# A change to a kernel

A Trainium2 kernel in raw Bass. Each change is traced through the code before it is run; then its result is given, and at the end why.

## The kernel

This version passes the check below. Parts that the changes do not touch are left out, as marked.

~~~python
import concourse.bass as bass
from concourse import mybir
from contextlib import ExitStack
F32 = mybir.dt.float32
F32R = mybir.dt.float32r
ALU = mybir.AluOpType
ACT = mybir.ActivationFunctionType
AX = mybir.AxisListType
P = 128
B, NQ, NK, D = 2, 1024, 2048, 512
KC = D // P
DFF = 4 * D
FC = DFF // P
H0, HD0 = 16, 32
H1, HD1 = 8, 64
S = 64
PP = 64
TB = 512
RT = TB // P
QB = NQ // TB
KB = NK // TB
KT = NK // P
EPS = 1e-5
VECTORS = [("ln_q_g", KC), ("ln_q_b", KC), ("ln_kv_g", KC), ("ln_kv_b", KC), ("bo", KC), ("b1", FC), ("b2", KC),
           ("g1", KC), ("beta1", KC), ("g2", KC), ("beta2", KC), ("b_in", KC), ("bq", KC), ("bk", KC), ("bv", KC),
           ("b_o", KC), ("b_prog", KC)]
COL = {}
for _name, _n in VECTORS:
    COL[_name] = sum(n for _, n in COL.values()) if COL else 0
    COL[_name] = (COL[_name], _n)
NCOLS = sum(n for _, n in VECTORS)
class Ctx:
    last = None
    def __init__(self, nc, phase):
        self.nc, self.phase, self.stack = nc, phase, ExitStack()
        self.sems, self.sem_stack = [], ExitStack()
    def __enter__(self):
        self.before = Ctx.last
        return self
    def __exit__(self, *a):
        if self.before:
            self.before[1].close()
        Ctx.last = (self.sems, self.sem_stack)
        return self.stack.__exit__(*a)
    def sb(self, name, shape, dt=F32):
        return self.stack.enter_context(self.nc.sbuf_tensor(f"{self.phase}_{name}", shape, dt))
    def bank(self, name, n=1):
        return self.stack.enter_context(self.nc.psum_tensor(f"{self.phase}_{name}", [P, n * TB], F32))
    def sem(self, name):
        self.sems.append(self.sem_stack.enter_context(self.nc.semaphore(f"{self.phase}_{name}")))
        return self.sems[-1]
    def clear_last(self, pool):
        if self.before:
            for sem in self.before[0]:
                pool.sem_clear(sem)
def wait(eng, sem, value):
    if not isinstance(value, int) or value > 0:
        eng.wait_ge(sem, value)
def wait_apart(eng, sem, value, passed):
    wait(eng, sem, value)
    if not isinstance(value, int):
        eng.sem_inc(passed, 1)
def each(eng, n, body):
    body(0)
    if n > 2:
        with eng.Fori(1, n - 1) as i:
            body(i)
    if n > 1:
        body(n - 1)
def is_last(i, n):
    return isinstance(i, int) and i == n - 1
def split3(pairs_a, pairs_b):
    return [(pairs_a[0], pairs_b[0]), (pairs_a[0], pairs_b[1]), (pairs_a[1], pairs_b[0])]
class Kept:
    def __init__(self, nc, stack):
        def sb(name, shape, dt=F32):
            return stack.enter_context(nc.sbuf_tensor(f"kept_{name}", shape, dt))
        self.ident = sb("ident", [P, P])
        self.ones = sb("ones", [P, P])
        self.halfpow = sb("halfpow", [P, RT])
# ... lines 81 to 86 left out
    def col(self, name, j, n=1):
        first = COL[name][0] + j
# ... lines 89 to 96 left out
        probs = c.sb("probs", [PP, B, NK])
        total = c.sb("total", [PP, B])
        mod_ps = c.bank("mod_ps")
        summed, multiplied, mod_done = c.sem("summed"), c.sem("multiplied"), c.sem("mod_done")
        with nc.Block() as block:
            @block.sync
            def _(sp):
                sp.dma_start(K.cols[:, :], A["cols"]).then_inc(loaded, 16)
                sp.dma_start(wprog[:, :], A["wprogT"]).then_inc(loaded, 16)
                sp.dma_start(probs[:, :, :], A["probsT"].rearrange("b p n -> p b n")).then_inc(probs_loaded, 16)
            @block.vector
            def _(dve):
                dve.wait_ge(loaded, 32)
                dve.tensor_scalar(K.half_b1[:, :], K.col("b1", 0, FC), 0.5, None, ALU.mult)
                dve.wait_ge(probs_loaded, 16)
                for b in range(B):
                    dve.tensor_reduce(total[:, b:b + 1], probs[:, b, :], AX.X, ALU.add).then_inc(summed, 1)
                dve.wait_ge(multiplied, KC)
                for m in range(KC):
                    dve.tensor_scalar(K.mod[:, m, :], mod_ps[:, m * B:(m + 1) * B], 1.0 / NK, K.col("b_prog", m),
                                      ALU.mult, ALU.add).then_inc(mod_done, 1)
            @block.tensor
            def _(pe):
                pe.wait_ge(loaded, 32)
                pe.wait_ge(summed, B)
                for m in range(KC):
                    pe.matmul(mod_ps[:, m * B:(m + 1) * B], wprog[:, m * P:(m + 1) * P], total[:, :],
                              start=True, stop=True).then_inc(multiplied, 1)
            @block.gpsimd
            def _(pool):
                c.clear_last(pool)
                pool.memset(K.ident[:, :], 0.0).then_inc(cleared, 1)
                pool.memset(K.ones[:, :], 1.0)
                pool.memset(K.halfpow[:, :], -0.5)
                pool.wait_ge(cleared, 1)
                pool.affine_select(out=K.ident[:, :], in_=K.ident[:, :], compare_op=ALU.not_equal, fill=1.0,
                                   base=0, pattern=[[-1, P]], channel_multiplier=1).then_inc(made, 1)
class Weight:
    def __init__(self, name, src, gain, beta, extra, biascol):
        self.name, self.src, self.gain, self.beta, self.extra, self.biascol = name, src, gain, beta, extra, biascol
def normalize_and_project(nc, phase, K, rows, nblocks, row_weights, col_weights):
    weights = [w for w, *_ in row_weights] + [w for w, *_ in col_weights]
    NW = len(weights)
# ... lines 140 to 154 stand in the diff
        rstd = c.sb("rstd", [P, RT])
        out_rows = c.sb("out_rows", [P, RING, D])
        out_hi = c.sb("out_hi", [P, RING, TB], F32R)
        out_lo = c.sb("out_lo", [P, RING, TB], F32R)
        turned = [c.bank(f"turned{i}") for i in range(2)]
        acc = [c.bank(f"acc{i}") for i in range(RING)]
        beta_ps = c.bank("beta_ps")
        w_rounded, w_split, beta_done, bias_kept = (
            c.sem(x) for x in ("w_rounded", "w_split", "beta_done", "bias_kept"))
        w_loaded = [c.sem(f"w_loaded{i}") for i in range(2)]
        x_loaded, stats_done, aggregated, eps_done, rstd_done, norm_done = (
            c.sem(x) for x in ("x_loaded", "stats_done", "aggregated", "eps_done", "rstd_done", "norm_done"))
        turned_done, hi_done, lo_done = (c.sem(x) for x in ("turned_done", "hi_done", "lo_done"))
        acc_done = c.sem("acc_done")
        passed = c.sem("passed")
        rows_ready, hi_ready, lo_ready = c.sem("rows_ready"), c.sem("hi_ready"), c.sem("lo_ready")
        rows_stored = [c.sem(f"rows_stored{i}") for i in range(RING)]
        cols_stored = [c.sem(f"cols_stored{i}") for i in range(RING)]
# ... lines 173 to 198 stand in the diff
                    sp.wait_ge(cols_stored[slot], 32 * (NM // RING) * nblocks)
            @block.gpsimd
            def _(pool):
                c.clear_last(pool)
                def body(i):
                    wait(pool, norm_done, RT * i)
                    wait_apart(pool, aggregated, RT * i + RT, passed)
                    pool.tensor_scalar(var_eps[:, :], mv[:, :, 1], EPS, None, ALU.add).then_inc(eps_done, 1)
                    pool.wait_ge(eps_done, i + 1)
                    pool.tensor_tensor(rstd[:, :], var_eps[:, :], K.halfpow[:, :], ALU.pow).then_inc(rstd_done, 1)
# ... lines 209 to 215 stand in the diff
                        dve.tensor_scalar(w_hi[n][:, kc, :], w_raw[:, n % 2, kc, :], gain, None,
                                          ALU.mult).then_inc(w_rounded, 1)
                    for kc in range(KC):
                        gain = K.col(w.gain, kc)
                        dve.wait_ge(w_rounded, KC * n + kc + 1)
# ... lines 221 to 228 stand in the diff
                    else:
                        dve.tensor_tensor(kept, beta_ps[:, KC * n:KC * n + KC],
                                          K.col(w.extra, 0, KC), ALU.add).then_inc(bias_kept, 1)
                def norm(i):
                    dve.wait_ge(x_loaded, 16 * i + 16)
                    for rt in range(RT):
                        dve.bn_stats(stats[:, rt, :], x_in[:, rt, :]).then_inc(stats_done, 1)
                    for rt in range(RT):
                        wait_apart(dve, stats_done, RT * i + rt + 1, passed)
                        dve.bn_aggr(mv[:, rt, :], stats[:, rt, :]).then_inc(aggregated, 1)
                    dve.wait_ge(rstd_done, i + 1)
                    wait(dve, turned_done, KC * i)
                    for rt in range(RT):
# ... lines 242 to 256 stand in the diff
                        dve.scalar_tensor_tensor(out=out_lo[:, k % RING, :], in0=acc[(NR + k) % RING][:, :],
# ... lines 258 to 295 stand in the diff
                            pe.wait_ge(lo_done, KC * i + kc - 1)
                        else:
                            wait(pe, lo_done, KC * i + kc - 1)
                        for rt in range(RT):
# ... lines 300 to 307 stand in the diff
                                pe.wait_ge(rows_ready, NR * i + back + 1)
                            else:
                                pe.wait_ge(lo_ready, NM * i + back - NR + 1)
                        else:
                            wait(pe, lo_ready, NM * i + g - RING + 1)
# ... lines 313 to 329 stand in the diff
        self.pe_units = pe_units
        self.nh = P // hd
        self.scale = hd ** -0.5
LAYER0 = Layer(H0, HD0, [(97, [(0, "hi"), (32, "lo"), (64, "hi")], [(0, "hi"), (32, "hi"), (64, "lo")], 96)], 96, 4, (4, 8, 13, 14))
LAYER1 = Layer(H1, HD1, [(128, [(0, "hi"), (64, "hi")], [(0, "hi"), (64, "lo")], None),
                         (96, [(0, "lo")], [(0, "hi")], 64)], 128, 4, ())
def attention(nc, phase, K, layer, k, q, v, out, qblocks, v_bias):
    NH, HD, QPS, NBUF = layer.nh, layer.hd, len(qblocks), layer.bufs
    BODY = B * QPS
    NM = NH * RT * KB
    RING = 3
    SHIFT = 3 - NM % RING
    R = NM + SHIFT
    S_UNIT = 3
    CHUNKS = 4
    FINISH = range(S_UNIT + 2, S_UNIT + CHUNKS + 4)
    SHIFT_UNIT = KT - 2
    share = [4 if u in FINISH else 5 for u in range(SHIFT_UNIT)] + [0, 0]
    m_upto = [NM * sum(share[:u]) // sum(share) for u in range(KT + 1)]
    NBLK = KC * BODY
    NLOAD = sum(len(kp) + len(qp) for _, kp, qp, _ in layer.stacks)
    QC = QPS * TB
    parts = {"hi": 0, "lo": 1}
    WIDTH = NH * TB
    POOLED = [u for u in range(KT) if u not in layer.pe_units]
    NA = len(POOLED) - 1
    with Ctx(nc, phase) as c:
        k_st = [c.sb(f"k_stack{n}", [rows, B, NH, NK], F32R) for n, (rows, *_) in enumerate(layer.stacks)]
        q_st = [c.sb(f"q_stack{n}", [rows, B, NH, QC], F32R) for n, (rows, *_) in enumerate(layer.stacks)]
        v_sb = c.sb("v", [P, B, KT, P])
        probs = c.sb("probs", [P, NBUF, WIDTH])
        sums = c.sb("sums", [P, 2, WIDTH])
        maxima = c.sb("maxima", [P, NH * RT, KB])
        top = c.sb("top", [P, NH * RT])
        top_row = c.sb("top_row", [NH * RT, P], F32R)
        sums_kept = c.sb("sums_kept", [P, TB])
        outs_kept = c.sb("outs_kept", [P, TB])
        recip = c.sb("recip", [P, TB])
        normed = c.sb("normed", [P, TB])
        out_hi = c.sb("out_hi", [P, 2, TB], F32R)
        out_lo = c.sb("out_lo", [P, 2, TB], F32R)
        work = c.bank("work", 3 + RING)
        scores = [work[:, TB * i:TB * (i + 1)] for i in (0, 1, 2, 1)]
# ... lines 373 to 391 left out
        def uses(n):
            if is_last(n, NBLK):
# ... lines 394 to 403 left out
        with nc.Block() as block:
            @block.sync
            def _(sp):
                def load(g, b):
                    for n, (rows, kp, qp, _) in enumerate(layer.stacks):
                        for first, part in kp:
                            src = k[parts[part]][:, g, b * KB:(b + 1) * KB, :].rearrange("(h p) n t -> p h (n t)", p=HD)
                            sp.dma_start(k_st[n][first:first + HD, b].bitcast(F32), src).then_inc(set_loaded[b], 16)
                        for first, part in qp:
                            q0 = b * QB + qblocks[0]
                            src = q[parts[part]][:, g, q0:q0 + QPS, :].rearrange("(h p) n t -> p h (n t)", p=HD)
                            sp.dma_start(q_st[n][first:first + HD, b].bitcast(F32), src).then_inc(set_loaded[b], 16)
                    for n in range(KB):
                        src = v[b * KB + n, :, :, :].rearrange("p t (g d) -> g p t d", g=KC)[g, :, :, :]
                        sp.dma_start(v_sb[:, b, n * RT:(n + 1) * RT, :], src).then_inc(v_loaded[b], 16)
                def shift(j, at):
# ... lines 420 to 422 left out
                    for h in range(NH):
                        sp.dma_start(dst[:, h, :].bitcast(F32).rearrange("o (t c) -> o t c", t=RT),
                                     top_row[h * RT:(h + 1) * RT, :].bitcast(F32)).then_inc(shift_loaded, 16)
# ... lines 426 to 435 left out
                def body(g):
                    for j in range(BODY):
                        n = g * BODY + j
                        b, qb = place(j)
                        first = isinstance(g, int) and g == 0
                        if qb == 0 and b == 0 and not first:
                            sp.wait_ge(pv_done, KT * n)
                            load(g, B - 1)
                        if qb == 0 and b > 0 and not is_last(g, KC):
                            sp.wait_ge(pv_done, KT * n)
                            load(g + 1, b - 1)
                        if j > 0:
                            store(n - 1, j - 1, g)
                        elif not first:
                            store(n - 1, BODY - 1, g - 1)
                        if not is_last(n, NBLK):
                            at = use(n, NM)[0]
                            shift((j + 1) % BODY, at)
                each(sp, KC, body)
# ... lines 455 to 458 left out
            def _(act):
                def keep_outs(n):
                    act.wait_ge(pv_done, KT * (n + 1))
                    wait(act, out_normed, n)
                    act.activation(outs_kept[:, :], outs[:, :], ACT.Copy).then_inc(outs_read, 1)
                def keep_sums(n):
                    act.wait_ge(sums_done, n + 1)
                    wait(act, recip_done, CHUNKS * n)
                    act.activation(sums_kept[:, :], sum_ps[:, :], ACT.Copy).then_inc(sums_read, 1)
                def body(g):
                    for j in range(BODY):
                        n = g * BODY + j
                        for u in range(KT):
                            U = KT * n + u
                            if not (isinstance(n, int) and n == 0):
                                if u == 1:
                                    keep_outs(n - 1)
                                elif u == S_UNIT + 1:
                                    keep_sums(n - 1)
                            for h in range(NH):
                                act.wait_ge(scores_ready, NH * U + h + 1)
                                if h == 0:
                                    wait(act, pv_done, U - NBUF + 1)
                                    added = pooled_upto(n, u - NBUF)
                                    if added is not None:
                                        wait(act, pooled, added)
                                act.activation(probs[:, (KT * j + u) % NBUF, h * TB:(h + 1) * TB],
                                               scores[(NH * u + h) % 4], ACT.Exp, scale=layer.scale).then_inc(probs_ready, 1)
                each(act, KC, body)
# ... lines 488 to 490 left out
            def _(pool):
                c.clear_last(pool)
                rows, shift_row = layer.stacks[-1][0], layer.stacks[-1][3]
                if rows > shift_row + 1:
                    pool.memset(k_st[-1][shift_row:rows].bitcast(F32), 0.0)
                    pool.memset(q_st[-1][shift_row:rows].bitcast(F32), 0.0).then_inc(cleared, 1)
                    pool.wait_ge(cleared, 1)
                pool.memset(k_st[-1][shift_row:shift_row + 1].bitcast(F32), -1.0).then_inc(ready, 1)
                def body(g):
                    for j in range(BODY):
                        n = g * BODY + j
                        acc = sums[:, j % 2, :]
                        for i in range(1, NA + 1):
                            u = POOLED[i]
                            pool.wait_ge(probs_ready, NH * (KT * n + u + 1))
                            if i == 1:
                                wait(pool, sums_done, n - 1)
                                old = probs[:, (KT * j + POOLED[0]) % NBUF, :]
                            else:
                                pool.wait_ge(pooled, NA * n + i - 1)
                                old = acc
                            pool.tensor_tensor(acc, old, probs[:, (KT * j + u) % NBUF, :], ALU.add).then_inc(pooled, 1)
                each(pool, KC, body)
            @block.vector
            def _(dve):
# ... lines 516 to 519 left out
                def take_shift(n, at, slot):
                    dve.wait_ge(small_full, at + SHIFT)
                    wait(dve, shift_loaded, 16 * NH * n)
                    dve.tensor_copy(top_row[:, :], small[slot][0:NH * RT, 0:P]).then_inc(small_free, SHIFT)
# ... lines 524 to 526 left out
                def finish(g, j, step):
                    n, jj = g * BODY + j, j % 2
                    bias = v_bias[:, bass.ds(g, 1)]
                    if step < CHUNKS:
                        cols = slice(step * TB // CHUNKS, (step + 1) * TB // CHUNKS)
                        if step == 0:
                            dve.wait_ge(sums_read, n + 1)
                            wait(dve, out_normed, n)
                        dve.reciprocal(recip[:, cols], sums_kept[:, cols]).then_inc(recip_done, 1)
                    elif step == CHUNKS:
# ... lines 537 to 540 left out
                        wait(dve, out_stored[jj], 32 * (g * (BODY // 2) + j // 2))
                        dve.tensor_scalar(out_hi[:, jj, :], normed[:, :], bias, None, ALU.add).then_inc(out_rounded, 1)
                    else:
                        dve.wait_ge(out_rounded, n + 1)
                        dve.scalar_tensor_tensor(out=out_lo[:, jj, :], in0=normed[:, :], scalar=bias,
                                                 in1=out_hi[:, jj, :].bitcast(F32), op0=ALU.add,
                                                 op1=ALU.subtract).then_inc(out_ready, 1)
# ... lines 548 to 555 left out
                def body(g):
                    for j in range(BODY):
                        n = g * BODY + j
                        for u in range(KT):
                            mine = [(x, kind, m) for x, (unit, kind, m) in enumerate(uses(n)) if unit == u]
                            for i, (x, kind, m) in enumerate(mine):
                                if i < NH:
                                    take(n, x, kind, m)
                            if u in FINISH and not (isinstance(n, int) and n == 0):
                                finish(*before(g, j), u - FINISH[0])
                            for x, kind, m in mine[NH:]:
                                take(n, x, kind, m)
                            if u == SHIFT_UNIT - 1 and not is_last(n, NBLK):
                                take_top(use(n, NM)[0])
                def take(n, x, kind, m):
                    if kind == "max":
# ... lines 572 to 574 left out
                each(dve, KC, body)
# ... lines 576 to 578 left out
            def _(pe):
                def product_for_max(g, j, m, bank):
                    b, qb = place(j)
                    h, qt, kb = m // KB // RT, m // KB % RT, m % KB
                    if m == 0 and qb == 0:
                        pe.wait_ge(set_loaded[b], 16 * NLOAD * (g + 1))
                    rows = layer.max_rows
                    q0 = qb * TB + qt * P
                    return pe.matmul(bank, q_st[0][0:rows, b, h, q0:q0 + P],
                                     k_st[0][0:rows, b, h, kb * TB:(kb + 1) * TB], start=True, stop=True)
                def next_max(n, g, j, x, m):
                    at, slot = use(n, x)
                    wait(pe, small_free, at - RING + 1)
                    product_for_max(*after(g, j), m, small[slot]).then_inc(small_full, 1)
                def turn_shift(n, at, slot):
                    pe.wait_ge(top_done, n + 1)
                    wait(pe, small_free, at - RING + 1)
                    pe.transpose(small[slot][0:NH * RT, 0:P], top[:, :], K.ident[:, :]).then_inc(small_full, SHIFT)
                def multiply_v(g, j, kt):
# ... lines 598 to 602 left out
                    if kt == 0:
                        wait(pe, outs_read, n)
# ... lines 605 to 608 left out
                    if kt in layer.pe_units:
                        first = kt == layer.pe_units[0]
                        if first:
                            wait(pe, sums_read, n)
# ... lines 613 to 616 left out
                def multiply_sums(g, j):
                    n = g * BODY + j
                    pe.wait_ge(pooled, NA * (n + 1))
                    if not layer.pe_units:
                        wait(pe, sums_read, n)
# ... lines 622 to 634 left out
                def body(g):
                    for j in range(BODY):
                        n = g * BODY + j
                        b, qb = place(j)
                        for u in range(KT):
                            U = KT * n + u
                            mine = [(x, kind, m) for x, (unit, kind, m) in enumerate(uses(n)) if unit == u]
                            maxes = [(x, m) for x, kind, m in mine if kind == "max"]
                            shifts = [x for x, kind, _ in mine if kind == "shift"]
                            for x in shifts:
                                turn_shift(n + 1, *use(n, x))
                            for h in range(NH):
                                for x, m in maxes[h:h + 1]:
                                    next_max(n, g, j, x, m)
                                X = NH * U + h
                                wait(pe, probs_ready, X - 1 if h % 2 else X - 3)
                                if u == 0 and h == 0:
                                    pe.wait_ge(shift_loaded, 16 * NH * (n + 1))
                                for s, (rows, *_) in enumerate(layer.stacks):
                                    ins = pe.matmul(scores[(NH * u + h) % 4], k_st[s][0:rows, b, h, u * P:(u + 1) * P],
                                                    q_st[s][0:rows, b, h, qb * TB:(qb + 1) * TB],
                                                    start=(s == 0), stop=(s == len(layer.stacks) - 1))
                                ins.then_inc(scores_ready, 1)
                            for x, m in maxes[NH:]:
                                next_max(n, g, j, x, m)
                            if u > 0:
                                multiply_v(g, j, u - 1)
                            elif not (isinstance(n, int) and n == 0):
                                multiply_v(*before(g, j), KT - 1)
                            if u == S_UNIT and not (isinstance(n, int) and n == 0):
                                multiply_sums(*before(g, j))
                each(pe, KC, body)
                multiply_v(KC - 1, BODY - 1, KT - 1)
                multiply_sums(KC - 1, BODY - 1)
def project_and_add(nc, phase, K, w_src, a, residual, bias, out):
    NB = B * QB
    RING = 4
    with Ctx(nc, phase) as c:
# ... lines 673 to 679 left out
        w_loaded, w_rounded, w_split = c.sem("w_loaded"), c.sem("w_rounded"), c.sem("w_split")
        loaded = [c.sem(f"loaded{i}") for i in range(2)]
        acc_done, biased, y_ready = c.sem("acc_done"), c.sem("biased"), c.sem("y_ready")
        stored = [c.sem(f"stored{i}") for i in range(RING)]
        with nc.Block() as block:
# ... lines 685 to 705 left out
            def _(dve):
# ... lines 707 to 709 left out
                for kc in range(KC):
                    dve.wait_ge(w_rounded, kc + 1)
                    dve.tensor_tensor(w[1][:, kc, :], w_raw[:, kc, :], w[0][:, kc, :].bitcast(F32),
                                      ALU.subtract).then_inc(w_split, 1)
                for i in range(NB):
# ... lines 715 to 718 left out
                    for m in range(KC):
                        dve.wait_ge(biased, KC * i + m + 1)
                        dve.wait_ge(acc_done, KC * i + m + 1)
# ... lines 722 to 725 left out
            def _(pe):
                pe.wait_ge(w_split, KC)
                for i in range(NB):
                    pe.wait_ge(loaded[i % 2], 48 * (i // 2 + 1))
                    for m in range(KC):
# ... lines 731 to 733 left out
                        for kc in range(KC):
                            for lhsT, rhs in split3((w[0][:, kc, m * P:(m + 1) * P], w[1][:, kc, m * P:(m + 1) * P]),
# ... lines 736 to 738 left out
                        ins.then_inc(acc_done, 1)
def feed_forward(nc, phase, K, w1_src, w2_src, x, out):
# ... lines 741 to 743 left out
    with Ctx(nc, phase) as c:
# ... lines 745 to 757 left out
        w_rounded, w_split = c.sem("w_rounded"), c.sem("w_split")
# ... lines 759 to 771 left out
        with nc.Block() as block:
            @block.sync
            def _(sp):
                for q in range(NPC):
                    if q >= 2:
                        sp.wait_ge(w_split, PER * (q - 1))
# ... lines 778 to 804 left out
            def _(dve):
                def split_weights(q):
# ... lines 807 to 809 left out
                    for k in range(PER):
                        dve.wait_ge(w_rounded, PER * q + k + 1)
                        dve.tensor_tensor(split_part(q, k, 1), raw[q % 2][:, k, :], split_part(q, k, 0).bitcast(F32),
                                          ALU.subtract).then_inc(w_split, 1)
                split_weights(0)
                def split_x(i):
# ... lines 816 to 820 left out
                    for kc in range(KC):
                        dve.wait_ge(x_rounded, KC * i + kc + 1)
                        dve.tensor_tensor(xs[1][:, kc, :], x_sb[:, kc, :], xs[0][:, kc, :].bitcast(F32),
                                          ALU.subtract).then_inc(x_split, 1)
                split_x(0)
                for i in range(NB):
                    for f in range(FC):
# ... lines 828 to 847 left out
                        dve.tensor_tensor(hs[1][:, n % RING, :], h2[:, n % 2, :], hs[0][:, n % RING, :].bitcast(F32),
                                          ALU.subtract).then_inc(h_split, 1)
# ... lines 850 to 857 left out
            def _(pe):
                def hidden(n):
                    f = n % FC
                    if n < FC and f % PER == 0:
                        pe.wait_ge(w_split, PER * (2 * (f // PER) + 1))
# ... lines 863 to 865 left out
                    for kc in range(KC):
                        for lhsT, rhs in split3((w1[0][:, kc, f * P:(f + 1) * P], w1[1][:, kc, f * P:(f + 1) * P]),
# ... lines 868 to 871 left out
                def down(n):
                    f = n % FC
                    if n < FC and f % PER == 0:
                        pe.wait_ge(w_split, PER * (2 * (f // PER) + 2))
# ... lines 876 to 878 left out
                    for m in range(KC):
                        for s, (lhsT, rhs) in enumerate(split3(
# ... lines 881 to 895 left out
def normalize_features(nc, phase, K, x, gain, beta, w_src, extra, biascol, out, recurrence=None):
# ... lines 897 to 899 left out
    with Ctx(nc, phase) as c:
# ... lines 901 to 915 left out
        w_loaded, w_made, w_rounded, w_split = c.sem("w_loaded"), c.sem("w_made"), c.sem("w_rounded"), c.sem("w_split")
        bias_done, bias_kept = c.sem("bias_done"), c.sem("bias_kept")
# ... lines 918 to 922 left out
        acc_done, hi_ready, lo_ready = c.sem("acc_done"), c.sem("hi_ready"), c.sem("lo_ready")
# ... lines 924 to 933 left out
        with nc.Block() as block:
# ... lines 935 to 958 left out
            def _(act):
# ... lines 960 to 971 left out
                for i in range(NB):
                    for kc in range(KC):
                        act.wait_ge(xn_done, KC * i + kc + 1)
                        if i and kc == 0:
                            act.wait_ge(acc_done, MO * i)
                        act.activation(xs[0][:, kc, :], xn[:, kc, :], ACT.Copy).then_inc(x_rounded, 1)
# ... lines 978 to 981 left out
                    if i == 0:
                        act.wait_ge(bias_kept, 1)
                    for m in range(MO):
                        act.wait_ge(acc_done, MO * i + m + 1)
# ... lines 986 to 996 left out
            def _(dve):
# ... lines 998 to 1010 left out
                for kc in range(KC):
                    dve.wait_ge(w_rounded, kc + 1)
                    dve.scalar_tensor_tensor(out=w[1][:, kc, :], in0=w_raw[:, kc, :], scalar=K.col(gain, kc),
                                             in1=w[0][:, kc, :].bitcast(F32), op0=ALU.mult,
                                             op1=ALU.subtract).then_inc(w_split, 1)
# ... lines 1016 to 1041 left out
                if extra is None:
                    dve.tensor_copy(bias, bias_ps[:, 8:8 + MO]).then_inc(bias_kept, 1)
                else:
                    dve.tensor_tensor(bias, bias_ps[:, 8:8 + MO], K.col(extra, 0, MO), ALU.add).then_inc(bias_kept, 1)
                dve.wait_ge(bias_kept, 1)
                for i in range(NB):
# ... lines 1048 to 1053 left out
                    for kc in range(KC):
                        dve.wait_ge(x_rounded, KC * i + kc + 1)
                        dve.tensor_tensor(xs[1][:, kc, :], xn[:, kc, :], xs[0][:, kc, :].bitcast(F32),
                                          ALU.subtract).then_inc(x_split, 1)
# ... lines 1058 to 1061 left out
                    if not recurrence:
                        for m in range(MO):
# ... lines 1064 to 1066 left out
                            dve.scalar_tensor_tensor(out=o_lo[:, m, :], in0=acc[m][:, :], scalar=bias[:, m:m + 1],
                                                     in1=o_hi[:, m, :].bitcast(F32), op0=ALU.add,
                                                     op1=ALU.subtract).then_inc(lo_ready, 1)
# ... lines 1070 to 1074 left out
            def _(pe):
# ... lines 1076 to 1117 left out
                pe.wait_ge(w_split, KC)
                for i in range(NB):
# ... lines 1120 to 1122 left out
                    for m in range(MO):
# ... lines 1124 to 1127 left out
                        for kc in range(KC):
                            for lhsT, rhs in split3((w[0][:, kc, m * P:(m + 1) * P], w[1][:, kc, m * P:(m + 1) * P]),
# ... lines 1130 to 1132 left out
                        ins.then_inc(acc_done, 1)
                    if i + 2 < NB:
                        variance(i + 2)
def recur(nc, phase, K, aT):
    BK = TB // SN
    with Ctx(nc, phase) as c:
# ... lines 1139 to 1143 left out
        both = c.sb("both", [S, 2])
# ... lines 1145 to 1154 left out
        with nc.Block() as block:
# ... lines 1156 to 1160 left out
            def _(dve):
# ... lines 1162 to 1178 left out
                dve.tensor_tensor(d, h[:, SL, :, 0:SC - 1], h[:, 0, :, 1:SC], ALU.subtract).then_inc(checked, 1)
# ... lines 1180 to 1222 left out
            def _(pe):
                def steps(p):
                    drive = K.drive[:, 0:SL, :, :].rearrange("p l b c -> p (l b c)")
                    for q in range(SL // BK):
                        wait(pe, h_done, SL * p)
# ... lines 1228 to 1247 left out
def give_out(nc, phase, K, cmat, x3, out):
    NB = B * QB
    RING = 4
    with Ctx(nc, phase) as c:
# ... lines 1252 to 1262 left out
        acc_done, y_ready = c.sem("acc_done"), c.sem("y_ready")
        stored = [c.sem(f"stored{i}") for i in range(RING)]
        with nc.Block() as block:
# ... lines 1266 to 1285 left out
            def _(dve):
# ... lines 1287 to 1290 left out
                for b in range(B):
# ... lines 1292 to 1294 left out
                    dve.tensor_tensor(s_both[S:P, b, :], states[:, b, :], s_both[0:S, b, :].bitcast(F32),
                                      ALU.subtract).then_inc(s_split, 1)
# ... lines 1297 to 1300 left out
                dve.tensor_tensor(c_low[0:S, :], c_raw[:, :], c_both[0:S, :].bitcast(F32), ALU.subtract).then_inc(c_split, 1)
                for i in range(NB):
                    dve.wait_ge(loaded[i % 2], 16 * (i // 2 + 1))
                    for m in range(KC):
                        dve.wait_ge(acc_done, KC * i + m + 1)
# ... lines 1306 to 1310 left out
            def _(pe):
                pe.wait_ge(c_cleared, 1)
                pe.wait_ge(c_split, 3)
                for i in range(NB):
                    b, t0 = i // QB, i % QB * TB
                    pe.wait_ge(s_split, b + 1)
                    for m in range(KC):
# ... lines 1318 to 1320 left out
                        pe.matmul(acc[m][:, :], c_low[:, m * P:(m + 1) * P], s_both[:, b, t0:t0 + TB],
                                  start=False, stop=True).then_inc(acc_done, 1)
def build(nc, A):
    def scratch(name, shape, dt=F32):
        return nc.dram_tensor(name, shape, dt, kind="Internal").ap()
# ... lines 1326 to 1331 left out
    v0, v1 = (scratch(f"v{n}", [B * KB, P, RT, D]) for n in range(2))
# ... lines 1333 to 1339 left out
    with ExitStack() as stack:
# ... lines 1341 to 1343 left out
        ctx_rows = A["ctx"].rearrange("b (n t p) d -> (b n) p t d", p=P, t=RT)
        x_rows = A["x"].rearrange("b (n t p) d -> (b n) p t d", p=P, t=RT)
# ... lines 1346 to 1382 left out
def kernel(**inputs):
# ... lines 1384 to 1388 left out
    for name, a in layout(inputs).items():
        a = np.ascontiguousarray(a)
        arrays[name] = a
        A[name] = nc.dram_tensor(name, a.shape, mybir.dt.from_np(a.dtype), kind="ExternalInput").ap()
    A["outT"] = nc.dram_tensor("outT", (P, KC, B * QB, TB), F32, kind="ExternalOutput").ap()
# ... lines 1394 to 1396 left out
~~~

## The check

Each version is built for the chip and then run in the instruction-level simulator with its race detector on. The run must end, and the outputs must be finite and agree with the reference within bounds. A version can fail by a data race, a semaphore race, a deadlock, NaN or inf, wrong values, a read of memory that it has not written, or a refusal by the build. The simulator fills memory that was never written with NaN and refuses most reads of bytes that still belong to an earlier tile.

## Change 1, to the kernel above

~~~diff
--- before.py
+++ after.py
@@ -140,15 +140,21 @@
     groups = [("rows", n, rt) for n in range(len(row_weights)) for rt in range(RT)]
     groups += [("cols", n, m) for n in range(len(col_weights)) for m in range(KC)]
     NG, NR, NM = len(groups), len(row_weights) * RT, len(col_weights) * KC
+    TURN_AT = max(NR, NG // 2)
     RING = 4
+    def each_block(eng, body):
+        def two(pair):
+            for half in range(2):
+                body(2 * pair + half, half)
+        each(eng, nblocks // 2, two)
     with Ctx(nc, phase) as c:
         w_raw = c.sb("w_raw", [P, 2, KC, D])
         w_hi = [c.sb(f"{w.name}_hi", [P, KC, D], F32R) for w in weights]
         w_lo = [c.sb(f"{w.name}_lo", [P, KC, D], F32R) for w in weights]
         x_in = c.sb("x_in", [P, RT, D])
         x_norm = c.sb("x_norm", [P, RT, D])
-        xt_hi = c.sb("xt_hi", [P, KC, TB], F32R)
-        xt_lo = c.sb("xt_lo", [P, KC, TB], F32R)
+        xt_hi = c.sb("xt_hi", [P, 2, KC, TB], F32R)
+        xt_lo = c.sb("xt_lo", [P, 2, KC, TB], F32R)
         stats = c.sb("stats", [P, RT, 6])
         mv = c.sb("mv", [P, RT, 2])
         var_eps = c.sb("var_eps", [P, RT])
@@ -173,26 +179,29 @@
         with nc.Block() as block:
             @block.sync
             def _(sp):
+                sp.dma_start(x_in[:, :, :], rows[0, :, :, :]).then_inc(x_loaded, 16)
                 for n, w in enumerate(weights):
                     if n >= 2:
                         sp.wait_ge(w_split, n - 1)
                         sp.wait_ge(beta_done, n - 1)
                     sp.dma_start(w_raw[:, n % 2], w.src).then_inc(w_loaded[n % 2], 16)
-                sp.dma_start(x_in[:, :, :], rows[0, :, :, :]).then_inc(x_loaded, 16)
-                def body(i):
-                    if not is_last(i, nblocks):
-                        sp.wait_ge(norm_done, RT * i + RT)
-                        sp.dma_start(x_in[:, :, :], rows[i + 1, :, :, :]).then_inc(x_loaded, 16)
+                    if n == min(1, NW - 1):
+                        sp.wait_ge(norm_done, RT)
+                        sp.dma_start(x_in[:, :, :], rows[1, :, :, :]).then_inc(x_loaded, 16)
+                def body(i, half):
                     for r in range(NR):
                         _, n, rt = groups[r]
                         sp.wait_ge(rows_ready, NR * i + r + 1)
                         sp.dma_start(row_weights[n][1][i, :, rt, :], out_rows[:, r % RING, :]).then_inc(rows_stored[r % RING], 16)
+                    if not isinstance(i, int) or i + 2 < nblocks:
+                        sp.wait_ge(norm_done, RT * (i + 1) + RT)
+                        sp.dma_start(x_in[:, :, :], rows[i + 2, :, :, :]).then_inc(x_loaded, 16)
                     for k in range(NM):
                         _, n, m = groups[NR + k]
                         sp.wait_ge(lo_ready, NM * i + k + 1)
                         sp.dma_start(col_weights[n][1][:, m, i, :], out_hi[:, k % RING, :].bitcast(F32)).then_inc(cols_stored[k % RING], 16)
                         sp.dma_start(col_weights[n][2][:, m, i, :], out_lo[:, k % RING, :].bitcast(F32)).then_inc(cols_stored[k % RING], 16)
-                each(sp, nblocks, body)
+                each_block(sp, body)
                 for slot in range(RING):
                     if NR:
                         sp.wait_ge(rows_stored[slot], 16 * (NR // RING) * nblocks)
@@ -209,7 +218,7 @@
                 each(pool, nblocks, body)
             @block.vector
             def _(dve):
-                for n, w in enumerate(weights):
+                def split_weight(n, w):
                     dve.wait_ge(w_loaded[n % 2], 16 * (n // 2) + 16)
                     for kc in range(KC):
                         gain = K.col(w.gain, kc)
@@ -221,8 +230,8 @@
                         ins = dve.scalar_tensor_tensor(out=w_lo[n][:, kc, :], in0=w_raw[:, n % 2, kc, :], scalar=gain,
                                                        in1=w_hi[n][:, kc, :].bitcast(F32), op0=ALU.mult, op1=ALU.subtract)
                     ins.then_inc(w_split, 1)
-                for n, w in enumerate(weights):
-                    dve.wait_ge(beta_done, NW)
+                def keep_bias(n, w):
+                    dve.wait_ge(beta_done, n + 1)
                     kept = K.bias[:, w.biascol:w.biascol + KC]
                     if w.extra is None:
                         dve.tensor_copy(kept, beta_ps[:, KC * n:KC * n + KC]).then_inc(bias_kept, 1)
@@ -242,15 +251,24 @@
                         dve.tensor_scalar(x_norm[:, rt, :], x_in[:, rt, :], mv[:, rt, 0:1], rstd[:, rt:rt + 1],
                                           ALU.subtract, ALU.mult).then_inc(norm_done, 1)
                 norm(0)
+                split_weight(0, weights[0])
+                def low_parts(i, half):
+                    for kc in range(KC):
+                        dve.wait_ge(hi_done, KC * i + kc + 1)
+                        dve.tensor_tensor(xt_lo[:, half, kc, :], turned[kc % 2][:, :], xt_hi[:, half, kc, :].bitcast(F32),
+                                          ALU.subtract).then_inc(lo_done, 1)
+                low_parts(0, 0)
+                for n in range(1, NW):
+                    split_weight(n, weights[n])
+                for n, w in enumerate(weights):
+                    keep_bias(n, w)
                 dve.wait_ge(bias_kept, NW)
-                def body(i):
-                    for kc in range(KC):
-                        dve.wait_ge(hi_done, KC * i + kc + 1)
-                        dve.tensor_tensor(xt_lo[:, kc, :], turned[kc % 2][:, :], xt_hi[:, kc, :].bitcast(F32),
-                                          ALU.subtract).then_inc(lo_done, 1)
+                def body(i, half):
                     if not is_last(i, nblocks):
                         norm(i + 1)
                     for k in range(NM):
+                        if k == TURN_AT - NR and not is_last(i, nblocks):
+                            low_parts(i + 1, 1 - half)
                         _, n, m = groups[NR + k]
                         dve.wait_ge(hi_ready, NM * i + k + 1)
                         wait(dve, cols_stored[k % RING], 32 * (NM // RING * i + k // RING))
@@ -258,38 +276,42 @@
                                                  scalar=K.bias_of(col_weights[n][0], m),
                                                  in1=out_hi[:, k % RING, :].bitcast(F32), op0=ALU.add,
                                                  op1=ALU.subtract).then_inc(lo_ready, 1)
-                each(dve, nblocks, body)
+                each_block(dve, body)
             @block.scalar
             def _(act):
-                act.wait_ge(bias_kept, NW)
-                def body(i):
+                def high_parts(i, half):
                     for kc in range(KC):
                         act.wait_ge(turned_done, KC * i + kc + 1)
                         if kc == 0:
-                            wait(act, acc_done, NG * i)
-                        act.activation(xt_hi[:, kc, :], turned[kc % 2][:, :], ACT.Copy).then_inc(hi_done, 1)
+                            wait(act, acc_done, NG * (i - 1))
+                        act.activation(xt_hi[:, half, kc, :], turned[kc % 2][:, :], ACT.Copy).then_inc(hi_done, 1)
+                high_parts(0, 0)
+                def body(i, half):
                     for r in range(NR):
                         act.wait_ge(acc_done, NG * i + r + 1)
                         wait(act, rows_stored[r % RING], 16 * (NR // RING * i + r // RING))
                         act.activation(out_rows[:, r % RING, :], acc[r % RING][:, :], ACT.Copy).then_inc(rows_ready, 1)
                     for k in range(NM):
                         _, n, m = groups[NR + k]
+                        if k == TURN_AT - NR and not is_last(i, nblocks):
+                            high_parts(i + 1, 1 - half)
+                        if k == 0 and isinstance(i, int) and i == 0:
+                            act.wait_ge(bias_kept, NW)
                         act.wait_ge(acc_done, NG * i + NR + k + 1)
                         wait(act, cols_stored[k % RING], 32 * (NM // RING * i + k // RING))
                         act.activation(out_hi[:, k % RING, :], acc[(NR + k) % RING][:, :], ACT.Identity,
                                        bias=K.bias_of(col_weights[n][0], m)).then_inc(hi_ready, 1)
-                each(act, nblocks, body)
+                each_block(act, body)
             @block.tensor
             def _(pe):
-                for n, w in enumerate(weights):
+                def multiply_beta(n, w):
                     pe.wait_ge(w_loaded[n % 2], 16 * (n // 2) + 16)
                     for m in range(KC):
                         for kc in range(KC):
                             ins = pe.matmul(beta_ps[:, KC * n + m:KC * n + m + 1], w_raw[:, n % 2, kc, m * P:(m + 1) * P],
                                             K.col(w.beta, kc), start=(kc == 0), stop=(kc == KC - 1))
                     ins.then_inc(beta_done, 1)
-                pe.wait_ge(w_split, NW)
-                def body(i):
+                def turn(i):
                     pe.wait_ge(norm_done, RT * i + RT)
                     for kc in range(KC):
                         if kc >= 2:
@@ -300,8 +322,20 @@
                             ins = pe.transpose(turned[kc % 2][:, rt * P:(rt + 1) * P], x_norm[:, rt, kc * P:(kc + 1) * P],
                                                K.ident[:, :])
                         ins.then_inc(turned_done, 1)
+                turn(0)
+                def body(i, half):
                     pe.wait_ge(lo_done, KC * i + KC)
                     for g, (kind, n, m) in enumerate(groups):
+                        if isinstance(i, int) and i == 0 and m == 0:
+                            here = n if kind == "rows" else n + len(row_weights)
+                            if here < len(row_weights):
+                                multiply_beta(here, weights[here])
+                            elif here == len(row_weights):
+                                for later in range(here, NW):
+                                    multiply_beta(later, weights[later])
+                            pe.wait_ge(w_split, here + 1)
+                        if g == TURN_AT and not is_last(i, nblocks):
+                            turn(i + 1)
                         if g >= RING:
                             back = g - RING
                             if back < NR:
@@ -313,17 +347,17 @@
                         step = 0
                         for kc in range(KC):
                             if kind == "rows":
-                                parts = split3((xt_hi[:, kc, m * P:(m + 1) * P], xt_lo[:, kc, m * P:(m + 1) * P]),
+                                parts = split3((xt_hi[:, half, kc, m * P:(m + 1) * P], xt_lo[:, half, kc, m * P:(m + 1) * P]),
                                                (w_hi[n][:, kc, :], w_lo[n][:, kc, :]))
                             else:
                                 nn = len(row_weights) + n
                                 parts = split3((w_hi[nn][:, kc, m * P:(m + 1) * P], w_lo[nn][:, kc, m * P:(m + 1) * P]),
-                                               (xt_hi[:, kc, :], xt_lo[:, kc, :]))
+                                               (xt_hi[:, half, kc, :], xt_lo[:, half, kc, :]))
                             for lhsT, rhs in parts:
                                 ins = pe.matmul(acc[g % RING][:, :], lhsT, rhs, start=(step == 0), stop=(step == 3 * KC - 1))
                                 step += 1
                         ins.then_inc(acc_done, 1)
-                each(pe, nblocks, body)
+                each_block(pe, body)
 class Layer:
     def __init__(self, heads, hd, stacks, max_rows, bufs, pe_units):
         self.heads, self.hd, self.stacks, self.max_rows, self.bufs = heads, hd, stacks, max_rows, bufs
~~~

### Trace

1. Hunks in order.
 - Setup: new `TURN_AT`, an `each_block` that walks block pairs with a static `half`, and `xt_hi`/`xt_lo` grown to two halves.
 - Sync: `x_in` block 0 is loaded first, block 1 inside the weight loop, block i+2 inside body(i).
 - Vector: the weight loop becomes `split_weight`; the bias loop becomes `keep_bias`, with the wait on `beta_done` changed from `NW` to `n + 1`; `low_parts` is split off and placed before and inside the body.
 - Scalar: `high_parts` is split off; the `bias_kept` wait moves.
 - Tensor: `multiply_beta` and `turn` become functions, called inside block 0's groups and at `g == TURN_AT`; operands index `half`.

2. Space. Each xt buffer gains 4 * 512 * 4 = 8 KiB per partition, 16 KiB together. For four weights the phase's large buffers are w_raw 16, w_hi 32, w_lo 32, x_in 8, x_norm 8, xt 32 and out 24 KiB, so 152 KiB. The Trainium skill gives about 208 KiB usable. The kept tensors are partly left out, so the total stays open, but nothing printed suggests a shortage.

3. Loop indices. With `nblocks` 8, `each(eng, 4, two)` runs pair 0, Fori over 1 and 2, then pair 3. So i is 0, 1 static, 2 to 5 symbolic, 6, 7 static. With 4 blocks all are static. `half` equals i % 2 throughout, and `1 - half` is right for i+1. `is_last` is true only at the static 7 or 3. These close.

4. Do `x_in` loads match `norm`? Sync loads 0, then 1 after `sp.wait_ge(norm_done, RT)`. Body(0) waits `norm_done` 8 and loads rows[2]; symbolic i=5 loads rows[7]; i=6 and 7 load nothing. That is eight loads. `norm(i)` waits `16 * i + 16`, and each load follows completion of the norm that read the previous contents, so no two of these loads are in flight on `x_loaded`. With `NW` 1, `min(1, NW - 1)` is 0 and rows[1] is still loaded. Closed.

5. Are the xt halves safe? `high_parts(i)` writes half i % 2 after `wait(act, acc_done, NG * (i - 1))`, which means all groups through block i-2, the last reader of that half. At i=2 with NG=16 the value is 16: block 0 is finished. `low_parts` waits for `hi_done`, so it follows that wait too. The tensor body waits `lo_done` at `KC * i + KC` before reading, so both halves' writes precede reads. Closed for the first trips, a middle trip and the last.

6. Are the `turned` banks safe? The printed waits are `KC * i + kc - 1` on `lo_done`. For i=1: kc=0 needs 3 (kc=2 of block 0, same bank), kc=1 needs 4, kc=2 needs 5, kc=3 needs 6. Each is the previous user of that bank. Vector reads after `hi_done`, so scalar has left the bank first. `x_norm` is rewritten only after `turned_done` reaches `KC * i`. Closed.

7. Deadlock, with two row and two column weights (the call sites are left out, so this shape is an assumption): NR=8, NM=8, NG=16, TURN_AT=8. Tensor: turn(0), then g=0 does beta 0, g=4 does beta 1, g=8 does betas 2 and 3, waits `w_split` 3, then turn(1). Sync's third weight needs `w_split` 1 and `beta_done` 1; the fourth needs 2 and 2, met at g=4 before the `rows_ready` wait there. Row stores then begin, freeing `rows_stored` for r=4. Vector splits 1 to 3, keeps biases after betas 2 and 3, runs norm(1), then `low_parts(1)` at k=0. Scalar finishes eight rows, all of whose `acc_done` counts precede the turn, then `high_parts(1)`. No cycle.

8. Deadlock with one column weight: NR=0, NG=4, TURN_AT=2. Tensor does beta 0 at g=0, groups 0 and 1, then turn(1), which needs `lo_done` 5. Vector reaches that at k=2 after `hi_ready` 2, which needs `acc_done` 2 and, at block 0, `bias_kept`, which needs beta 0, done at g=0. No cycle here either.

9. Weight buffers. `w_raw[:, n % 2]` is reloaded after `w_split` and `beta_done` at n-1, so both readers of weight n-2 are done. Tensor waits `w_split` `here + 1` before using a weight, and row groups use weight 0 after 1. Closed.

10. `beta_ps`: does anything separate its reader from its writer? It is `c.bank("beta_ps")`, one 2 KiB bank of 128 partitions. Writers: `pe.matmul(beta_ps[:, KC * n + m:KC * n + m + 1], ...)` for every n. Reader: `beta_ps[:, KC * n:KC * n + KC]` on vector. The old wait, `dve.wait_ge(beta_done, NW)`, held every read until the last matmul. The new one is `dve.wait_ge(beta_done, n + 1)`. The columns are disjoint, but the Trainium skill's PSUM page says a tensor-engine write and a vector read of one bank and 32-partition quadrant at the same time collide even at disjoint columns, and asks for semaphores by bank.

11. Can another wait order them? With four weights, vector's keep_bias(0) follows split_weight(3), whose load needs `beta_done` 2, so betas 0 and 1 are past. Betas 2 and 3 come back to back at g=8 in
 `for later in range(here, NW): multiply_beta(later, weights[later])`.
 Between them tensor waits only for `w_loaded`. When beta 2 raises `beta_done` to 3, vector, if already waiting in keep_bias(2), reads columns 8 to 11 while beta 3's sixteen matmuls write columns 12 to 15 of the same bank. Tensor has no wait on `bias_kept` anywhere in the printed lines, so this read and those writes are unordered in both directions.

12. With one row and one column weight the gap remains: keep_bias(0) passes at `beta_done` 1, after split_weight(1), while multiply_beta(1) is issued at g=4 with only `w_loaded[1]` before it and `w_split` after it. Only a phase with a single weight escapes. `normalize_and_project` loops over rows and columns lists and reserves two `w_loaded` slots, so some call with more than one weight is very likely, though the calls are in left-out lines.

13. Remaining places. Scalar's `bias_kept` wait now precedes the first use of `K.bias_of` at block 0, k=0; vector waits it before its body. Row outputs use no bias. `acc` reuse keeps its old waits, and NG is a multiple of RING, so banks line up across blocks. Transposes and copies keep their dtypes and engines. All close.

14. Weighing. Pipelining, halves and counts hold, and no deadlock appears. The one fault is the weakened `beta_done` wait, which lets vector read a bank that tensor is still writing. Values would be right for the disjoint columns if nothing checked banks; the check counts a PSUM bank conflict as a data race. The forecast is a bank conflict on `beta_ps` in the first phase with two or more weights. The doubt left is whether the detector works by bank and whether a call has several weights.

Verdict before the run: it fails with a data race (chance of passing: 13 in 100).

### Result

The version failed with a data race.

~~~text
PsumBankConflict: PSUM bank conflict (core 0): DVE READ(ctx_beta_ps) and the earlier PE WRITE(ctx_beta_ps) both use PSUM bank 6, partitions 0-31, and nothing orders them: the earlier instruction is PE instruction #149 and engine DVE is only synchronized with PE instructions through #100.
Prior Instruction I-1623 :  PE Matmult wait:S[ctx_w_loaded0]>=32 out=[dt.float32@ctx_beta_ps_set+8:[[512, 128], [1, 1]]] in=[dt.float32@kept_cols_set+12:[[80, 128], [1, 1]], dt.float32@ctx_w_raw_set:[[4096, 128], [1, 128]]] start_tensor_calc=True stop_tensor_calc=False tile_size=(128, 128) tile_position=(0, 0) 
Current Instruction I-618 : DVE TensorCopy wait:S[ctx_beta_done]>=1 out=[dt.float32@kept_bias_set+8:[[32, 128], [1, 4]]] in=[dt.float32@ctx_beta_ps_set:[[512, 128], [1, 4]]]  update:S[ctx_bias_kept]++1
~~~

## Trying a fix

Step 10 found it: DVE TensorCopy, `S[ctx_beta_done]>=1`, reads bank 6 while PE #149 writes `ctx_beta_ps_set+8`, weight 2; DVE is synchronized with PE only through #100. Every read needs every beta matmul finished, so `keep_bias` must wait for `NW`.

~~~diff
--- before.py
+++ after.py
@@ -232,5 +232,5 @@
                     ins.then_inc(w_split, 1)
                 def keep_bias(n, w):
-                    dve.wait_ge(beta_done, n + 1)
+                    dve.wait_ge(beta_done, NW)
                     kept = K.bias[:, w.biascol:w.biascol + KC]
                     if w.extra is None:
~~~

`beta_done` at `NW` orders all writes of `beta_ps` before the first vector read, and later blocks write it no more. The risk is a cycle: tensor must reach its last beta without `norm(1)`. Those matmuls need only loads, splits and row groups, and `turn(1)` comes after them, so none appears. The call shapes are left out, and the early stop may have hidden a second fault in the halves or waits. Chance of passing: 88 in 100.

The patched version passed the check.

The pass confirms that `NW` closes the reported conflict and exposes no second fault; the patched version was not run on a chip. It cures the fault, giving up only the overlap of early bias copies with later beta matmuls. "Every read needs every beta matmul finished" is too strong: a tensor wait on `bias_kept` before the later matmuls would also order them, with `keep_bias` moved earlier.

## Why change 1 failed

The Trainium skill's PSUM page gives the deciding rule: one bank and quadrant count, even at disjoint columns. Before the change, `beta_done` at `NW` put every beta matmul ahead of the first read.

On a chip such an overlap raises `PSUM_COLLISION` and colliding reads mostly return wrong data, so a run on a chip can give wrong results; not run there.

The trace in hindsight. Steps 10 and 11 decided it. Step 11 illustrated it with `keep_bias(2)` against beta 3; the reported pair is `keep_bias(0)` against beta 2, which that step's own facts (betas 0 and 1 past, beta 2 not) already leave open.

Step 14 is false in "Values would be right for the disjoint columns if nothing checked banks": colliding reads mostly get wrong data whether or not the columns overlap. Step 7 is false where it says that vector "keeps biases after betas 2 and 3": in the failing version `keep_bias(0)` and `keep_bias(1)` wait only for `beta_done` 1 and 2, and only the copies for weights 2 and 3 wait for those betas. Its finding of no cycle does not rest on that.

Steps 7, 11 and 12 assumed the weight lists from left-out call sites. The failing run settles that the phase `ctx` has at least three weights and that the detector works by bank. The trace named no second fault, and the patched version showed none.

To carry over. When a wait for all producers is narrowed to the one whose columns are read, check whether later producers still write other columns of the same PSUM bank and quadrant with no other wait that orders those writes and the read. Disjoint columns do not separate a tensor-engine write from a vector read.
